# A change to a kernel

A Trainium2 kernel in raw Bass. Each change is traced through the code before it is run; then its result is given, and at the end why.

## The inputs

From the reference program:

~~~python
kernel_name = 'mk_gnn_resnorm_d2_gnn_r32_97d25c'
~~~

The reference program's inputs, by name, type and shape:

~~~text
x: float32 [3125, 256]
src: int32 [50000]
dst: int32 [50000]
edge_weight: float32 [50000]
L0_gnn_W: float32 [512, 256]
L0_gnn_b: float32 [256]
L1_gnn_Wl0: float32 [256, 256]
L1_gnn_Wr0: float32 [256, 256]
L1_gnn_att0: float32 [8, 32]
L1_gnn_b0: float32 [256]
L1_gnn_Wl1: float32 [256, 256]
L1_gnn_Wr1: float32 [256, 256]
L1_gnn_att1: float32 [8, 32]
L1_gnn_b1: float32 [256]
~~~

## The kernel

This version passes the check below. Parts that the changes do not touch are left out, as marked.

~~~python
import concourse.bass as bass
from concourse import mybir
from contextlib import ExitStack
FP32 = mybir.dt.float32
BF16 = mybir.dt.bfloat16
I32 = mybir.dt.int32
ALU = mybir.AluOpType
ACT = mybir.ActivationFunctionType
AX = mybir.AxisListType.X
P = 128
N, D, H, E = 3125, 256, 8, 50000
C = D // H
NT = -(-N // P)
NP = NT * P
# ... lines 15 to 20 left out
NI = -(-2 * PAIRS // G) * G
NG = NI // G
# ... lines 23 to 31 left out
XW = D + H
RW = D + 2 * H
# ... lines 34 to 38 left out
PIECES = 5
SLOPE = 0.2
EPS = 1e-5
LAST_EDGES = E - (P - 1) * EB
class Chain:
    def __init__(self, eng, sem, base=0):
        self.eng, self.sem, self.n = eng, sem, base
# ... lines 46 to 49 left out
def build(nc, x, src, dst, edge_weight, W0, b0, gat, out):
    top = ExitStack()
    def sb(name, shape, dt):
        return top.enter_context(nc.sbuf_tensor(name, shape, dt))
# ... lines 54 to 59 left out
    def piece(k):
        return slice(k * (NT // PIECES), (k + 1) * (NT // PIECES))
# ... lines 62 to 74 left out
        def sem(name):
            sems.append(nc.alloc_semaphore(name=f"s{k}_{name}"))
            return sems[-1]
        ps = lambda name, shape: ctx.enter_context(nc.psum_tensor(f"p{k}_{name}", shape, FP32))
        return ctx, sem, ps
    with top:
# ... lines 81 to 89 left out
        tab_d = dram("gather_table", [NP + 1, XW], FP32)
# ... lines 91 to 94 left out
        ident = sb("ident", [P, P], FP32)
# ... lines 96 to 98 left out
        X = sb("X", [P, NT * D], FP32)
        Xv = X[:, :].rearrange("p (t d) -> p t d", d=D)
# ... lines 101 to 103 left out
        ACC = node[:, 0:NT * RW].rearrange("p (t w) -> p t w", t=NT)
        TARGET = node[:, NT * RW:].rearrange("p (t w) -> p t w", t=NT)
        SUP = node[:, 0:NT * D].rearrange("p (t d) -> p t d", t=NT)
        WGT = node[:, NT * RW:NT * RW + NI]
# ... lines 108 to 115 left out
        OWN = sb("OWN", [P, NT, H], FP32)
        LBC = sb("LBC", [P, 4, G * P], BF16)
        OHT = sb("OHT", [P, 2, G * P], FP32)
# ... lines 119 to 121 left out
        ctx, sem, ps = stage()
        with ctx:
# ... lines 124 to 172 left out
            consts, chain = sem("consts"), sem("chain")
# ... lines 174 to 180 left out
            rows_in, rows_ready, pos_in, skips_ready = sem("rows_in"), sem("rows_ready"), sem("pos_in"), sem("skips_ready")
# ... lines 182 to 363 left out
                def _(act):
                    act.wait_ge(pad_set, 2)
                    load_edges(act, SIi, src, src_in)
                    for k, col in enumerate((NLOC[:, :], None, WGT, RESET, END[:, :])):
                        if col is not None:
                            act.wait_ge(trans, k + 1)
                            act.activation(col, psum_tr[k % 4][:, 0:NI], ACT.Copy).then_inc(evac_act, 1)
# ... lines 371 to 398 left out
        ctx, sem, ps = stage()
        with ctx:
# ... lines 401 to 417 left out
            with nc.Block() as block:
                @block.sync
                def _(sp):
                    for q in range(NG):
                        if q >= 4:
                            sp.wait_ge(hot_ready, q - 3)
                        sp.dma_start(LBC[:, q % 4, :], locals_of(q)).then_inc(loc_in[q % 4], 16)
                        if q == 40:
                            sp.wait_ge(edge_ready, 1)
                            sp.dma_start(tab_d[NP:NP + 1, :], NO_EDGE).then_inc(lines_stored, 16)
                            sp.wait_ge(lines_ready, 1)
                            sp.dma_start(line_d[:, :], LINES).then_inc(lines_stored, 16)
                    sp.wait_ge(lines_stored, 32)
# ... lines 431 to 492 left out
                def _(act):
                    for q in range(NG):
# ... lines 495 to 498 left out
                        for g in range(G):
                            i = G * q + g
                            ins = act.activation(U[:, q % 4, g, 0:D], expd[q % 2][:, g // 2, (g % 2) * D:(g % 2 + 1) * D], ACT.Copy,
                                                 scale=WGT[:, i:i + 1])
# ... lines 503 to 509 left out
                def _(pool):
                    for q in range(NG):
                        pool.wait_ge(u_ready, q + 1)
                        pool.nop(nofuse=True)
                        for g in range(G):
                            i = G * q + g
                            pool.indirect_dma_start(sup_d[:, :], bass.IndirectOffsetOnAxis(POSI[:, i:i + 1], 0), U[:, q % 4, g, :], None,
                                                    bounds_check=EP - 1, oob_is_err=False).then_inc(scattered[q % 4], 16)
                    for s in range(4):
                        pool.wait_ge(scattered[s], 64 * len(range(s, NG, 4)))
        ctx, sem, ps = stage()
        with ctx:
# ... lines 522 to 524 left out
            rows_in = [sem(f"rows_in{k}") for k in range(4)]
# ... lines 526 to 539 left out
                def _(sp):
                    def one(v, s, turn, past):
                        j = sp.value_load(JROW[0:1, bass.ds(v, 1)], min_val=0, max_val=NJ)
                        m = group_of(v - j, EB // G - 1)
                        if past == 4:
                            sp.wait_ge(sum_ready, v - 3)
                        sp.dma_start(U[:, s], sup_rows[bass.ds(m, 1)].rearrange("a p g w -> (a p) g w")).then_inc(rows_in[s], 16)
                    visits(sp, one)
                @block.gpsimd
                def _(pool):
                    pool.memset(SUP, 0.0).then_inc(cleared, 1)
# ... lines 551 to 576 left out
                def _(pe):
                    def one(v, s, turn, past):
                        pe.wait_ge(hot_ready, v + 1)
                        if past == 4:
                            pe.wait_ge(added, v - 3)
                        for g in range(G):
                            ins = pe.matmul(sums[s][:, 0:D], OH[:, s % 2, g, :], U[:, s, g, 0:D], start=(g == 0), stop=(g == G - 1))
                        ins.then_inc(sum_ready, 1)
                    visits(pe, one)
        WB = sb("WB", [P, 4 * D], FP32)
        VEC = sb("VEC", [P, 3, D], FP32)
        STATS = sb("STATS", [P, NT, 8], FP32)
        MOM = sb("MOM", [P, NT, 2], FP32)
        RSTD = sb("RSTD", [P, NT, 2], FP32)
        x1_d = dram("x1", [NP, D], FP32)
        X1 = gath[:, 0:NT * D].rearrange("p (t d) -> p t d", d=D)
# ... lines 593 to 606 left out
        def layernorm(dve, moments, rooted, chain, count, normed, summed=None):
# ... lines 608 to 623 left out
        ctx, sem, ps = stage()
        with ctx:
            psum_t = [ps(f"t{k}", [P, 512]) for k in range(2)]
            psum_o = [ps(f"o{k}", [P, 512]) for k in range(2)]
            w_in, copied, transposed, evacuated, product, chain, moments, rooted, normed, stored = (
                sem("w_in"), sem("copied"), sem("transposed"), sem("evacuated"), sem("product"), sem("chain"),
                sem("moments"), sem("rooted"), sem("normed"), sem("stored"))
# ... lines 631 to 633 left out
                def _(sp):
                    sp.dma_start(WB[:, :].rearrange("p (k n) -> p k n", k=4), W0.rearrange("(k p) n -> p k n", p=P)).then_inc(w_in, 16)
                    sp.dma_start(VEC[:, 0, :], b0.rearrange("(a n) -> a n", a=1).broadcast_to([P, D])).then_inc(w_in, 16)
                    for k in range(PIECES):
                        sp.wait_ge(normed, k + 1)
                        sp.dma_start(x1_d[:, :].rearrange("(t p) d -> p t d", p=P)[:, piece(k)], Xv[:, piece(k)]).then_inc(stored, 16)
                    sp.wait_ge(stored, 16 * PIECES)
                @block.gpsimd
                def _(pool):
                    def one(t, s, turn):
                        if past(t, 4):
                            pool.wait_ge(transposed, t - 3)
                        pool.tensor_copy(XS[:, s, 0:D].unsqueeze(1), Xv[:, bass.ds(t, 1), :])
                        pool.tensor_copy(XS[:, s, D:2 * D].unsqueeze(1), SUP[:, bass.ds(t, 1), :]).then_inc(copied, 1)
                    lagged(pool, one, 0)
                @block.scalar
                def _(act):
                    def one(t, s, turn):
                        act.wait_ge(transposed, t + 1)
                        if past(t, 2):
                            act.wait_ge(product, t - 1)
                        act.activation(XT[:, s % 2, :], psum_t[s % 2][:, :], ACT.Copy).then_inc(evacuated, 1)
                    lagged(act, one, 0)
                    act.wait_ge(moments, 1)
                    act.activation(RSTD[:, :, 0], MOM[:, :, 1], ACT.Sqrt).then_inc(rooted, 1)
# ... lines 659 to 681 left out
                def _(dve):
                    dve.wait_ge(w_in, 32)
                    def one(q, s, turn):
                        s = s % 2
                        link = Chain(dve, chain, 2 * q)
                        dve.wait_ge(product, q + 1)
                        link(dve.tensor_tensor(O[:, s, :], psum_o[s][:, 0:D], VEC[:, 0, :], ALU.add))
                        dve.wait_ge(transposed, q + 1)
                        link(dve.scalar_tensor_tensor(Xv[:, bass.ds(q, 1), :], O[:, s, :].unsqueeze(1), 0.0, Xv[:, bass.ds(q, 1), :], ALU.max, ALU.add))
                    lagged(dve, one, 0)
                    layernorm(dve, moments, rooted, chain, 2 * NT, normed)
        Wl, Wr, att = gat[0][0:3]
        ctx, sem, ps = stage()
        with ctx:
            psum_t = [ps(f"t{k}", [P, 512]) for k in range(2)]
            psum_o = [ps(f"o{k}", [P, 512]) for k in range(2)]
            w_in, copied, transposed, evacuated, product, att_ready, rows_copied = (
                sem("w_in"), sem("copied"), sem("transposed"), sem("evacuated"), sem("product"), sem("att_ready"), sem("rows_copied"))
            lin_ready, z_ready, sums_ready, linear, relu_ready, self_ready = (
                sem("lin_ready"), sem("z_ready"), sem("sums_ready"), sem("linear"), sem("relu_ready"), sem("self_ready"))
            rows_stored = [sem(f"rows_stored{k}") for k in range(4)]
            def part(at, n):
                return gath[:, 12 * D + at:12 * D + at + n]
            LR = part(0, 8 * XW).rearrange("p (s k w) -> p s k w", s=4, k=2)
            LIN = part(8 * XW, D)
            ZR = part(8 * XW + D, 2 * D).rearrange("p (s w) -> p s w", s=2)
            S8 = part(8 * XW + 3 * D, H)
            with nc.Block() as block:
                @block.sync
                def _(sp):
                    WBv = WB[:, :].rearrange("p (k n) -> p k n", k=2)
                    sp.dma_start(WBv[:, :, 0:D], Wl.rearrange("(k p) n -> p k n", p=P)).then_inc(w_in, 16)
                    sp.dma_start(WBv[:, :, D:2 * D], Wr.rearrange("(k p) n -> p k n", p=P)).then_inc(w_in, 16)
                    sp.dma_start(VEC[:, 2, :], att.rearrange("h c -> (h c)").rearrange("(a n) -> a n", a=1).broadcast_to([P, D])).then_inc(w_in, 16)
                    def one(t, s, turn):
                        sp.wait_ge(linear, t + 1)
                        sp.dma_start(tab_d[bass.ds(P * t, P), :], LR[:, s, 0, 0:XW]).then_inc(rows_stored[s], 16)
                    lagged(sp, one, 0)
                    for s in range(4):
                        sp.wait_ge(rows_stored[s], 16 * len(range(s, NT, 4)))
                @block.gpsimd
                def _(pool):
                    def copy(t, s):
                        if past(t, 4):
                            pool.wait_ge(transposed, t - 3)
                        pool.tensor_copy(XS[:, s, 0:D].unsqueeze(1), Xv[:, bass.ds(t, 1), :]).then_inc(copied, 1)
# ... lines 728 to 777 left out
                def _(dve):
# ... lines 779 to 783 left out
                    def one(t, s, turn):
                        now, prev = exists(t), past(t, 1)
                        o = (s - 1) % 4
                        if now:
# ... lines 788 to 793 left out
                            dve.tensor_tensor(ZR[:, s % 2, :], LR[:, s, 0, 0:D], LR[:, s, 1, 0:D], ALU.add).then_inc(z_ready, 1)
                        if prev:
# ... lines 796 to 799 left out
                            dve.tensor_reduce(S8, ZR[:, o % 2, :].rearrange("p (h c) -> p h c", c=C), AX, ALU.add).then_inc(sums_ready, 1)
                        if now:
                            dve.wait_ge(lin_ready, t + 1)
                            dve.tensor_reduce(LR[:, s, 0, D:D + H], LIN.rearrange("p (h c) -> p h c", c=C), AX, ALU.add).then_inc(linear, 1)
                            dve.wait_ge(z_ready, t + 1)
                            dve.scalar_tensor_tensor(ZR[:, s % 2, :], ZR[:, s % 2, :], 0.0, VEC[:, 2, :], ALU.max, ALU.mult).then_inc(relu_ready, 1)
                        if prev:
# ... lines 807 to 812 stand in the diff
                expd = [ps(f"expd{k}", [P, 2, 512]) for k in range(2)]
                sums = [ps(f"sums{k}", [P, 512]) for k in range(2)]
                turned = ps("turned", [P, 512])
                factors = ps("factors", [P, 512])
# ... lines 817 to 822 left out
                def own_buf(name, shape):
                    return ctx.enter_context(nc.sbuf_tensor(f"{name}{layer}", shape, FP32))
# ... lines 825 to 834 left out
                BOTH = line[0:1, 0:2 * (NEXT + 2)].rearrange("p (b w) -> p b w", b=2)[:, :, 0:KX].rearrange("p b (h k) -> p b h k", h=H)[:, :, :, 0:K]
                ENDS = line[0:1, 2 * NEXT + 4:2 * NEXT + 4 + 2 * P]
                DROP = line[0:1, 2 * NEXT + 4 + 2 * P:2 * NEXT + 4 + 2 * P + H]
                def by_head(a):
# ... lines 839 to 845 stand in the diff
                by_row, ends_ready, in_rows, carried, copied, grow_ready = (
                    sem("by_row"), sem("ends_ready"), sem("in_rows"), sem("carried"), sem("copied"), sem("grow_ready"))
                handed, maxima, final, shifted, exps, grown, risen = (
                    sem("handed"), sem("maxima"), sem("final"), sem("shifted"), sem("exps"), sem("grown"), sem("risen"))
                near, hots, by_pool, by_dve, summed, added, chain, set_up = (
                    sem("near"), sem("hots"), sem("by_pool"), sem("by_dve"), sem("summed"), sem("added"), sem("chain"), sem("set_up"))
                STEPS = NG + LAG + WG + 1
                def groups(u):
                    return min(WG, NG - WG * u)
# ... lines 855 to 868 left out
                with nc.Block() as block:
                    @block.sync
                    def _(sp):
# ... lines 872 to 875 left out
                        def ahead(sp):
                            sp.dma_start(VEC[:, 0, :], bias.rearrange("(a n) -> a n", a=1).broadcast_to([P, D])).then_inc(next_in, 16)
                            if layer < len(gat) - 1:
                                Wl, Wr, att = gat[layer + 1][0:3]
                                WBv = WB[:, :].rearrange("p (k n) -> p k n", k=2)
                                sp.dma_start(WBv[:, :, 0:D], Wl.rearrange("(k p) n -> p k n", p=P)).then_inc(next_in, 16)
                                sp.dma_start(WBv[:, :, D:2 * D], Wr.rearrange("(k p) n -> p k n", p=P)).then_inc(next_in, 16)
                                sp.dma_start(VEC[:, 1, :], att.rearrange("h c -> (h c)").rearrange("(a n) -> a n", a=1).broadcast_to([P, D])).then_inc(next_in, 16)
                        for q in range(NG):
                            if q == NG // 2:
                                ahead(sp)
                            if q % WG == 0 and q:
                                lines(q // WG - 1)
                            if q >= 4:
# ... lines 890 to 896 stand in the diff
                            if q >= RING:
                                pool.wait_ge(summed, 2 * (q - RING + 1))
                            pool.nop(nofuse=True)
                            for g in range(G):
                                i = G * q + g
                                pool.indirect_dma_start(ROWS[:, i % (RING * G), 0:XW], None, tab_d[:, :],
                                                        bass.IndirectOffsetOnAxis(SRCI[:, i:i + 1], 0)).then_inc(gathered[q % RING], 16)
                        for q in range(NG + RING - 2):
                            a = q - RING + 2
                            if a >= 0:
                                pool.wait_ge(exps, 2 * (a // WG) + 2)
                                weigh(pool, a, 0, 2, slots(a, 0, 2)[:, :, D:XW]).then_inc(by_pool, 1)
                            if q < NG:
# ... lines 910 to 963 left out
                    def _(dve):
# ... lines 965 to 970 left out
                        def product(q):
# ... lines 972 to 974 left out
                            for k in range(2):
                                ins = dve.scalar_tensor_tensor(Tv[:, q % 2, 2 * k:2 * k + 2, :, 0:C].rearrange("p g h c -> p g h c"),
# ... lines 977 to 1009 left out
                        def shift(u):
# ... lines 1011 to 1015 left out
                            dve.tensor_tensor(SHIFTED[:, 0:n, :], SC[:, u % 2, :, 0:n].rearrange("p h k -> p k h"), TOP, ALU.subtract).then_inc(shifted, 1)
                            dve.tensor_tensor(at_chunk(u, n)[:, :, XW:RW], TOP, END[:, K * u:K * u + n].unsqueeze(2).broadcast_to([P, n, H]),
                                              ALU.mult).then_inc(shifted, 1)
                        def add_sum(a, k, tiles):
# ... lines 1020 to 1023 left out
                            dve.tensor_tensor(ACC[:, bass.ds(j, 1), :], ACC[:, bass.ds(j, 1), :], sums[k][:, 0:RW].unsqueeze(1), ALU.add).then_inc(added, 1)
                        def grow(u, tile):
                            R = ACC[:, bass.ds(tile, 1), 0:D].rearrange("p a (h c) -> p (a h) c", h=H)
                            S = ACC[:, bass.ds(tile, 1), D:XW].rearrange("p a h -> p (a h)")
                            dve.wait_ge(grown, u + 1)
# ... lines 1029 to 1037 stand in the diff
                            if t < NG:
                                product(t)
                            if u is not None:
                                ends(u)
                            if t < NG:
# ... lines 1043 to 1045 left out
                            if 1 <= a <= NG:
                                add_sum(a - 1, 0, tiles)
                            if 0 <= a < NG:
# ... lines 1049 to 1062 left out
                    def _(act):
# ... lines 1064 to 1077 left out
                        def own(a):
# ... lines 1079 to 1111 left out
                        for t in range(STEPS):
# ... lines 1113 to 1125 left out
                            if 0 <= a < NG:
# ... lines 1127 to 1131 left out
                            u = chunk_at(t, 2)
                            if u is not None:
                                rise(u)
                                factor(u)
# ... lines 1136 to 1220 stand in the diff
                            def evacuate(t):
                                act.wait_ge(transposed, t + 1)
                                if t >= 2:
                                    act.wait_ge(product, t - 1)
                                act.activation(XT[:, t % 2, 0:D], psum_t[t % 2][:, 0:D], ACT.Copy).then_inc(evacuated, 1)
# ... lines 1226 to 1257 stand in the diff
                                pe.wait_ge(evacuated, t + 1)
                                if t >= 2:
                                    pe.wait_ge(lin_copied, t - 1)
                                for k in range(2):
                                    pe.matmul(psum_o[t % 2][:, :], XT[:, t % 2, k * P:(k + 1) * P], WB[:, 2 * k * D:2 * (k + 1) * D],
                                              start=(k == 0), stop=(k == 1))
                                for k in range(2):
                                    ins = pe.matmul(psum_l[t % 2][:, 0:H], XT[:, t % 2, k * P:(k + 1) * P], WA[:, k, :],
                                                    start=(k == 0), stop=(k == 1))
                                ins.then_inc(product, 1)
# ... lines 1268 to 1387 stand in the diff
    import numpy as np
    import concourse.bacc as bacc
    from concourse.bass_utils import run_bass_kernel_spmd as run
    nc = bacc.Bacc("TRN2", target_bir_lowering=False, num_devices=1)
    arrays, ins = {}, []
    for name in _INS:
        a = np.ascontiguousarray(inputs[name])
        arrays[f"in_{name}"] = a
        ins.append(nc.dram_tensor(f"in_{name}", a.shape, mybir.dt.from_np(a.dtype), kind="ExternalInput").ap())
    out = nc.dram_tensor("out_0", (N, D), FP32, kind="ExternalOutput").ap()
    gat = [ins[6:10], ins[10:14]]
    build(nc, *ins[:6], gat, out)
    r = run(nc, [arrays], core_ids=[0])
    return r.results[0]["out_0"]
~~~

## The check

Each version is built for the chip and then run in the instruction-level simulator with its race detector on. The run must end, and the outputs must be finite and agree with the reference within bounds. A version can fail by a data race, a semaphore race, a deadlock, NaN or inf, wrong values, a read of memory that it has not written, or a refusal by the build. The simulator fills memory that was never written with NaN and refuses most reads of bytes that still belong to an earlier tile.

## Change 1, to the kernel above

~~~diff
--- before.py
+++ after.py
@@ -807,6 +807,8 @@
                             dve.wait_ge(sums_ready, t)
                             dve.tensor_tensor(OWN[:, bass.ds(t - 1, 1), :], S8.unsqueeze(1), LR[:, o, 0, D:D + H].unsqueeze(1), ALU.add).then_inc(self_ready, 1)
                     lagged(dve, one, 1)
+        XL = TARGET
+        WA = sb("WA", [P, 2 * H], FP32)[:, :].rearrange("p (k h) -> p k h", k=2)
         for layer, (_, _, _, bias) in enumerate(gat):
             ctx, sem, ps = stage()
             with ctx:
@@ -839,7 +841,7 @@
                     return a.rearrange("p (h k) -> p h k", h=H)
                 loc_in = [sem(f"loc_in{k}") for k in range(4)]
                 line_in = [sem(f"line_in{k}") for k in range(2)]
-                next_in = sem("next_in")
+                next_in, rows_back = sem("next_in"), sem("rows_back")
                 gathered = [sem(f"gathered{k}") for k in range(RING)]
                 hot_t, expanded, lin_ready, weighted, scored = (
                     sem("hot_t"), sem("expanded"), sem("lin_ready"), sem("weighted"), sem("scored"))
@@ -890,7 +892,10 @@
                                 sp.wait_ge(hot_t, q - 3)
                             sp.dma_start(LBC[:, q % 4, :], locals_of(q)).then_inc(loc_in[q % 4], 16)
                         lines(NW - 1)
+                        sp.wait_ge(expanded, NG)
+                        sp.dma_start(XL, tab_d[0:NP, 0:D].rearrange("(t p) d -> p t d", p=P)).then_inc(rows_back, 16)
                         sp.wait_ge(next_in, 64 if layer < len(gat) - 1 else 16)
+                        sp.wait_ge(rows_back, 16)
                     @block.gpsimd
                     def _(pool):
                         def gather(q):
@@ -1029,9 +1034,21 @@
                             dve.wait_ge(added, 2 * WG * u)
                             dve.tensor_tensor(R, R, GROW[:, :].unsqueeze(2).broadcast_to([P, H, C]), ALU.mult)
                             link(dve.tensor_tensor(S, S, GROW[:, :], ALU.mult))
+                        def next_weights():
+                            WT = OHT[:, 0, :].rearrange("p (k d) -> p k d", k=2)
+                            dve.wait_ge(next_in, 64)
+                            dve.wait_ge(hot_t, NG)
+                            dve.wait_ge(expanded, NG)
+                            dve.tensor_scalar(VEC[:, 2, :], VEC[:, 1, :], 1.0 - SLOPE, None, ALU.mult)
+                            link(dve.tensor_scalar(VEC[:, 1, :], VEC[:, 1, :], SLOPE, None, ALU.mult))
+                            link(dve.tensor_tensor(WT, WB[:, :].rearrange("p (k n) -> p k n", k=2)[:, :, 0:D],
+                                                   VEC[:, 1, :].unsqueeze(1).broadcast_to([P, 2, D]), ALU.mult))
+                            dve.tensor_reduce(WA, WT.rearrange("p k (h c) -> p k h c", c=C), AX, ALU.add)
                         tiles = fresh = None
                         for t in range(STEPS):
                             a = t - LAG
+                            if layer < len(gat) - 1 and t == NG + 3:
+                                next_weights()
                             if 0 <= a < NG and a % WG == 0:
                                 fresh = tiles_of(dve, 2 * a, 2 * groups(a // WG))
                             u, v = chunk_at(t, 1), chunk_at(t, 2)
@@ -1136,85 +1153,95 @@
                                 exponent(u)
             ctx, sem, ps = stage()
             with ctx:
-                XL = TARGET
                 SW = work[:, 0:NT * H].rearrange("p (t h) -> p t h", h=H)
                 DN, SHARE, EDGE = [work[:, k * NT * H:(k + 1) * NT * H].rearrange("p (t h) -> p t h", h=H) for k in (1, 2, 3)]
-                top_ready, exps_ready, chain, gelu_in, gelu_ready = (
-                    sem("top_ready"), sem("exps_ready"), sem("chain"), sem("gelu_in"), sem("gelu_ready"))
-                rows_in = [sem(f"rows_in{k}") for k in range(PIECES)]
-                EACH = NT // PIECES
+                kept = ps("kept", [P, 512])
+                KEEP = kept[:, 0:NT * H].rearrange("p (t h) -> p t h", h=H)
+                consts = ps("consts", [P, 512])
+                BIAS, SLANT = consts[:, 0:D], consts[:, D:2 * D]
+                top_ready, exps_ready, chain, shares_ready, own_ready, gelu_in, gelu_ready = (
+                    sem("top_ready"), sem("exps_ready"), sem("chain"), sem("shares_ready"), sem("own_ready"), sem("gelu_in"), sem("gelu_ready"))
+                BORDER = (0, 2, 6, 12, 18, 25) if layer < len(gat) - 1 else (0, 4, 9, 14, 20, 25)
+                def span(k):
+                    return slice(BORDER[k], BORDER[k + 1])
+                def size(k):
+                    return BORDER[k + 1] - BORDER[k]
                 def by_head(a):
-                    return a.unsqueeze(3).broadcast_to([P, EACH, H, C])
+                    return a.unsqueeze(3).broadcast_to([P, a.shape[1], H, C])
                 def split(a):
                     return a.rearrange("p t (h c) -> p t h c", h=H)
-                def fetch(sp):
-                    for k in range(PIECES):
-                        sp.dma_start(XL[:, piece(k)], tab_d[0:NP, 0:D].rearrange("(t p) d -> p t d", p=P)[:, piece(k)]).then_inc(rows_in[k], 16)
                 def shares(dve, link):
                     link(dve.tensor_scalar(DN, ACC[:, :, D:D + H], 0.0, -BIG, ALU.is_equal, ALU.mult))
                     link(dve.tensor_tensor(EDGE, ACC[:, :, XW:RW], DN, ALU.add))
                     link(dve.tensor_tensor(DN, EDGE, OWN[:, :, :], ALU.max))
                     dve.tensor_tensor(EDGE, EDGE, DN, ALU.subtract)
                     dve.tensor_tensor(SW, OWN[:, :, :], DN, ALU.subtract).then_inc(top_ready, 1)
+                    dve.tensor_copy(BIAS, VEC[:, 0, :])
                     dve.wait_ge(exps_ready, 1)
                     link(dve.tensor_tensor(DN, ACC[:, :, D:D + H], EDGE, ALU.mult))
                     link(dve.tensor_tensor(DN, DN, SW, ALU.add))
                     link(dve.tensor_scalar(DN, DN, 1e-16, None, ALU.max))
                     link(dve.reciprocal(DN, DN))
-                    dve.tensor_tensor(SHARE, SW, DN, ALU.mult)
-                    link(dve.tensor_tensor(EDGE, EDGE, DN, ALU.mult))
-                def merge(dve, link, k, part):
-                    Y = XL[:, piece(k)]
-                    A = ACC[:, piece(k), 0:D]
-                    if part == 0:
-                        link(dve.tensor_tensor(split(A), split(A), by_head(EDGE[:, piece(k)]), ALU.mult))
-                    if part == 1:
-                        dve.wait_ge(rows_in[k], 16)
-                        link(dve.tensor_tensor(split(Y), split(Y), by_head(SHARE[:, piece(k)]), ALU.mult))
-                    if part == 2:
-                        link(dve.tensor_tensor(Y, Y, A, ALU.add))
-                    if part == 3:
-                        dve.tensor_tensor(Y, Y, VEC[:, 0, :].unsqueeze(1).broadcast_to([P, EACH, D]), ALU.add).then_inc(gelu_in, 1)
+                    dve.tensor_tensor(SHARE, SW, DN, ALU.mult).then_inc(shares_ready, 1)
+                    link(dve.tensor_tensor(KEEP, EDGE, DN, ALU.mult))
+                def kept_part(dve, link, k):
+                    A = ACC[:, span(k), 0:D]
+                    link(dve.tensor_tensor(split(A), split(A), by_head(KEEP[:, span(k)]), ALU.mult))
+                def merge(dve, link, k):
+                    Y = XL[:, span(k)]
+                    dve.wait_ge(own_ready, k + 1)
+                    link(dve.tensor_tensor(Y, Y, ACC[:, span(k), 0:D], ALU.add))
+                    dve.tensor_tensor(Y, Y, BIAS.unsqueeze(1).broadcast_to([P, size(k), D]), ALU.add).then_inc(gelu_in, 1)
+                def own_parts(pool):
+                    pool.wait_ge(shares_ready, 1)
+                    for k in range(PIECES):
+                        Y = XL[:, span(k)]
+                        pool.tensor_tensor(split(Y), split(Y), by_head(SHARE[:, span(k)]), ALU.mult).then_inc(own_ready, 1)
                 def exponents(act):
                     act.wait_ge(top_ready, 1)
                     act.activation(EDGE, EDGE, ACT.Exp)
                     act.activation(SW, SW, ACT.Exp).then_inc(exps_ready, 1)
                 def gelu(act, k):
                     act.wait_ge(gelu_in, k + 1)
-                    act.activation(XL[:, piece(k)], XL[:, piece(k)], ACT.Gelu).then_inc(gelu_ready, 1)
+                    act.activation(XL[:, span(k)], XL[:, span(k)], ACT.Gelu).then_inc(gelu_ready, 1)
                 if layer < len(gat) - 1:
                     psum_t = [ps(f"t{k}", [P, 512]) for k in range(2)]
                     psum_o = [ps(f"o{k}", [P, 512]) for k in range(2)]
                     psum_l = [ps(f"l{k}", [P, 512]) for k in range(2)]
-                    weights_ready, x_ready, transposed, evacuated, product, rows_copied, lin_copied, target_copied = (
-                        sem("weights_ready"), sem("x_ready"), sem("transposed"), sem("evacuated"), sem("product"),
+                    x_ready, transposed, evacuated, product, rows_copied, lin_copied, target_copied = (
+                        sem("x_ready"), sem("transposed"), sem("evacuated"), sem("product"),
                         sem("rows_copied"), sem("lin_copied"), sem("target_copied"))
                     z_ready, weighted, self_ready = sem("z_ready"), sem("weighted"), sem("self_ready")
-                    rows_stored = [sem(f"rows_stored{k}") for k in range(4)]
-                    WBv = WB[:, :].rearrange("p (k n) -> p k n", k=2)
+                    DEEP = 6
+                    rows_stored = [sem(f"rows_stored{k}") for k in range(DEEP)]
                     def part(at, n):
                         return gath[:, 12 * D + at:12 * D + at + n]
-                    LR = part(0, 8 * XW).rearrange("p (s k w) -> p s k w", s=4, k=2)
-                    ZR = part(8 * XW, 2 * XW).rearrange("p (s h c) -> p s h c", s=2, h=H)
-                    WT = part(10 * XW, 2 * D)
-                    WA = part(10 * XW + 2 * D, 2 * H).rearrange("p (k h) -> p k h", k=2)
+                    LR = part(0, 2 * DEEP * XW).rearrange("p (s k w) -> p s k w", s=DEEP, k=2)
+                    ZR = part(2 * DEEP * XW, DEEP * XW).rearrange("p (s h c) -> p s h c", s=DEEP, h=H)
+                    def heads(a):
+                        return a.rearrange("p (h c) -> p h c", c=C)
                     with nc.Block() as block:
                         @block.sync
                         def _(sp):
-                            fetch(sp)
                             for t in range(NT):
                                 sp.wait_ge(lin_copied, t + 1)
-                                sp.dma_start(tab_d[P * t:P * t + P, :], LR[:, t % 4, 0, 0:XW]).then_inc(rows_stored[t % 4], 16)
-                            for s in range(4):
-                                sp.wait_ge(rows_stored[s], 16 * len(range(s, NT, 4)))
+                                sp.dma_start(tab_d[P * t:P * t + P, :], LR[:, t % DEEP, 0, 0:XW]).then_inc(rows_stored[t % DEEP], 16)
+                            for s in range(DEEP):
+                                sp.wait_ge(rows_stored[s], 16 * len(range(s, NT, DEEP)))
                         @block.gpsimd
                         def _(pool):
+                            own_parts(pool)
                             for t in range(NT):
-                                if t % EACH == 0:
-                                    pool.wait_ge(gelu_in, t // EACH + 1)
-                                    pool.memset(ACC[:, piece(t // EACH)], 0.0)
                                 pool.wait_ge(rows_copied, t + 1)
-                                pool.tensor_copy(TARGET[:, t, :], LR[:, t % 4, 1, 0:D]).then_inc(target_copied, 1)
+                                if t >= DEEP:
+                                    pool.wait_ge(self_ready, t - DEEP + 1)
+                                pool.tensor_tensor(ZR[:, t % DEEP, :, 0:C], heads(LR[:, t % DEEP, 0, 0:D]), heads(LR[:, t % DEEP, 1, 0:D]),
+                                                   ALU.add).then_inc(z_ready, 1)
+                                pool.tensor_copy(TARGET[:, t, :], LR[:, t % DEEP, 1, 0:D]).then_inc(target_copied, 1)
+                                if t + 1 in BORDER:
+                                    k = BORDER.index(t + 1) - 1
+                                    pool.wait_ge(gelu_in, k + 1)
+                                    pool.memset(ACC[:, span(k)], 0.0)
                         @block.scalar
                         def _(act):
                             exponents(act)
@@ -1226,32 +1253,32 @@
                             gelu(act, 0)
                             evacuate(0)
                             for t in range(NT):
-                                k = t // EACH
                                 if t + 1 < NT:
                                     evacuate(t + 1)
                                 act.wait_ge(product, t + 1)
-                                if t >= 4:
-                                    act.wait_ge(rows_stored[t % 4], 16 * (t // 4))
-                                    act.wait_ge(target_copied, t - 3)
-                                    act.wait_ge(z_ready, t - 3)
-                                act.activation(LR[:, t % 4, :, 0:D], psum_o[t % 2][:, :].rearrange("p (k d) -> p k d", k=2), ACT.Copy).then_inc(rows_copied, 1)
-                                if t >= 2:
-                                    act.wait_ge(self_ready, t - 1)
-                                act.activation(ZR[:, t % 2, :, C], psum_l[t % 2][:, 0:H], ACT.Copy)
-                                act.activation(LR[:, t % 4, 0, D:XW], psum_l[t % 2][:, 0:H], ACT.Copy).then_inc(lin_copied, 1)
-                                if t % EACH == 2 and k + 1 < PIECES:
-                                    gelu(act, k + 1)
+                                if t >= DEEP:
+                                    act.wait_ge(rows_stored[t % DEEP], 16 * (t // DEEP))
+                                    act.wait_ge(target_copied, t - DEEP + 1)
+                                    act.wait_ge(z_ready, t - DEEP + 1)
+                                act.activation(LR[:, t % DEEP, :, 0:D], psum_o[t % 2][:, :].rearrange("p (k d) -> p k d", k=2), ACT.Copy).then_inc(rows_copied, 1)
+                                if t >= DEEP:
+                                    act.wait_ge(self_ready, t - DEEP + 1)
+                                act.activation(ZR[:, t % DEEP, :, C], psum_l[t % 2][:, 0:H], ACT.Copy)
+                                act.activation(LR[:, t % DEEP, 0, D:XW], psum_l[t % 2][:, 0:H], ACT.Copy).then_inc(lin_copied, 1)
+                                for k in range(1, PIECES):
+                                    if t == BORDER[k - 1] + (2 if k > 1 else 0):
+                                        gelu(act, k)
                         @block.tensor
                         def _(pe):
                             def transpose(t):
-                                pe.wait_ge(x_ready, t // EACH + 1)
+                                if t in BORDER:
+                                    pe.wait_ge(x_ready, BORDER.index(t) + 1)
                                 if t >= 2:
                                     pe.wait_ge(evacuated, t - 1)
                                 for k in range(2):
                                     ins = pe.transpose(psum_t[t % 2][:, k * P:(k + 1) * P], Xv[:, t, k * P:(k + 1) * P], ident[:, :])
                                 ins.then_inc(transposed, 1)
                             transpose(0)
-                            pe.wait_ge(weights_ready, 1)
                             for t in range(NT):
                                 if t + 1 < NT:
                                     transpose(t + 1)
@@ -1268,120 +1295,123 @@
                         @block.vector
                         def _(dve):
                             link = Chain(dve, chain)
-                            def weights():
-                                dve.tensor_scalar(VEC[:, 2, :], VEC[:, 1, :], 1.0 - SLOPE, None, ALU.mult)
-                                link(dve.tensor_scalar(VEC[:, 1, :], VEC[:, 1, :], SLOPE, None, ALU.mult))
-                                link(dve.tensor_tensor(WT.rearrange("p (k d) -> p k d", k=2), WBv[:, :, 0:D],
-                                                       VEC[:, 1, :].unsqueeze(1).broadcast_to([P, 2, D]), ALU.mult))
-                                dve.tensor_reduce(WA, WT.rearrange("p (k h c) -> p k h c", k=2, c=C), AX, ALU.add).then_inc(weights_ready, 1)
                             def residual(k):
                                 dve.wait_ge(gelu_ready, k + 1)
-                                dve.tensor_tensor(Xv[:, piece(k)], Xv[:, piece(k)], XL[:, piece(k)], ALU.add).then_inc(x_ready, 1)
+                                dve.tensor_tensor(Xv[:, span(k)], Xv[:, span(k)], XL[:, span(k)], ALU.add).then_inc(x_ready, 1)
                             def own(t):
                                 dve.wait_ge(weighted, t + 1)
                                 dve.wait_ge(lin_copied, t + 1)
-                                dve.tensor_reduce(OWN[:, t, :], ZR[:, t % 2], AX, ALU.add).then_inc(self_ready, 1)
-                            shares(dve, link)
-                            for p in range(4):
-                                merge(dve, link, 0, p)
-                            weights()
-                            residual(0)
-                            for t in range(NT):
-                                k, i = t // EACH, t % EACH
-                                s = t % 4
-                                dve.wait_ge(rows_copied, t + 1)
-                                if t >= 2:
-                                    dve.wait_ge(self_ready, t - 1)
-                                Zt = ZR[:, t % 2, :, 0:C]
-                                dve.tensor_tensor(Zt, LR[:, s, 0, 0:D].rearrange("p (h c) -> p h c", c=C),
-                                                  LR[:, s, 1, 0:D].rearrange("p (h c) -> p h c", c=C), ALU.add).then_inc(z_ready, 1)
-                                if k + 1 < PIECES:
-                                    for p in {0: (0,), 1: (1, 2), 2: (3,)}.get(i, ()):
-                                        merge(dve, link, k + 1, p)
-                                    if i == 3:
-                                        residual(k + 1)
+                                dve.tensor_reduce(OWN[:, t, :], ZR[:, t % DEEP], AX, ALU.add).then_inc(self_ready, 1)
+                            def tile(t):
+                                Zt = ZR[:, t % DEEP, :, 0:C]
+                                dve.wait_ge(z_ready, t + 1)
+                                dve.scalar_tensor_tensor(Zt, Zt, 0.0, heads(SLANT), ALU.max, ALU.mult).then_inc(weighted, 1)
                                 if t:
                                     own(t - 1)
-                                dve.wait_ge(z_ready, t + 1)
-                                dve.scalar_tensor_tensor(Zt, Zt, 0.0, VEC[:, 2, :].rearrange("p (h c) -> p h c", c=C), ALU.max, ALU.mult).then_inc(weighted, 1)
+                            dve.tensor_copy(SLANT, VEC[:, 2, :])
+                            shares(dve, link)
+                            kept_part(dve, link, 0)
+                            merge(dve, link, 0)
+                            kept_part(dve, link, 1)
+                            residual(0)
+                            merge(dve, link, 1)
+                            kept_part(dve, link, 2)
+                            residual(1)
+                            for k in range(PIECES):
+                                if k + 2 < PIECES:
+                                    merge(dve, link, k + 2)
+                                for t in range(BORDER[k], BORDER[k] + 2):
+                                    tile(t)
+                                if k + 3 < PIECES:
+                                    kept_part(dve, link, k + 3)
+                                if k + 2 < PIECES:
+                                    residual(k + 2)
+                                for t in range(BORDER[k] + 2, BORDER[k + 1]):
+                                    tile(t)
                             own(NT - 1)
                 else:
-                    psum_x = [ps(f"x{k}", [P, 512]) for k in range(4)]
+                    sums_x = [ps(f"x{k}", [P, 512]) for k in range(6)]
                     x1_in = [sem(f"x1_in{k}") for k in range(PIECES)]
-                    joined, copied, moments, rooted, normed, stored = (
-                        sem("joined"), sem("copied"), sem("moments"), sem("rooted"), sem("normed"), sem("stored"))
+                    joined, moments, rooted, turned_over, normed, stored = (
+                        sem("joined"), sem("moments"), sem("rooted"), sem("turned_over"), sem("normed"), sem("stored"))
+                    DEEP = 12
+                    def joint(t):
+                        return sums_x[t // 2 % 6][:, t % 2 * D:(t % 2 + 1) * D]
                     with nc.Block() as block:
                         @block.sync
                         def _(sp):
-                            fetch(sp)
                             for k in range(PIECES):
-                                sp.dma_start(X1[:, piece(k)], x1_d[:, :].rearrange("(t p) d -> p t d", p=P)[:, piece(k)]).then_inc(x1_in[k], 16)
+                                sp.dma_start(X1[:, span(k)], x1_d[:, :].rearrange("(t p) d -> p t d", p=P)[:, span(k)]).then_inc(x1_in[k], 16)
                             for k in range(PIECES):
-                                sp.wait_ge(normed, k + 1)
-                                t0, t1 = k * EACH, min((k + 1) * EACH, NT - 1)
+                                sp.wait_ge(normed, BORDER[k + 1])
+                                t0, t1 = BORDER[k], min(BORDER[k + 1], NT - 1)
                                 sp.dma_start(out[t0 * P:t1 * P, :].rearrange("(t p) d -> p t d", p=P), Xv[:, t0:t1, :]).then_inc(stored, 16)
                             sp.dma_start(out[(NT - 1) * P:N, :], Xv[0:TAIL, NT - 1, :]).then_inc(stored, 16)
                             sp.wait_ge(stored, 16 * (PIECES + 1))
+                        @block.gpsimd
+                        def _(pool):
+                            own_parts(pool)
                         @block.scalar
                         def _(act):
-                            def copy(t):
-                                act.wait_ge(joined, t + 1)
-                                act.activation(Xv[:, t, :], psum_x[t % 4][:, 0:D], ACT.Copy).then_inc(copied, 1)
+                            def root(k):
+                                act.wait_ge(moments, k + 1)
+                                act.activation(RSTD[:, span(k), 0], MOM[:, span(k), 1], ACT.Sqrt).then_inc(rooted, 1)
+                            def scale(k):
+                                act.wait_ge(turned_over, k + 1)
+                                for t in range(BORDER[k], BORDER[k + 1]):
+                                    act.activation(Xv[:, t, :], joint(t), ACT.Identity, bias=MOM[:, t, 1:2], scale=RSTD[:, t, 1:2]).then_inc(normed, 1)
                             exponents(act)
-                            for k in range(PIECES + 2):
-                                if k < PIECES:
-                                    gelu(act, k)
-                                if 1 <= k <= PIECES:
-                                    for t in range((k - 1) * EACH, k * EACH):
-                                        copy(t)
-                                if k >= 2:
-                                    own = slice((k - 2) * EACH, (k - 1) * EACH)
-                                    act.wait_ge(moments, k - 1)
-                                    act.activation(RSTD[:, own, 0], MOM[:, own, 1], ACT.Sqrt).then_inc(rooted, 1)
+                            gelu(act, 0)
+                            gelu(act, 1)
+                            gelu(act, 2)
+                            root(0)
+                            root(1)
+                            scale(0)
+                            gelu(act, 3)
+                            scale(1)
+                            gelu(act, 4)
+                            for k in (2, 3, 4):
+                                root(k)
+                                scale(k)
                         @block.tensor
                         def _(pe):
                             for t in range(NT):
-                                if t % EACH == 0:
-                                    pe.wait_ge(x1_in[t // EACH], 16)
-                                if t >= 4:
-                                    pe.wait_ge(copied, t - 3)
-                                pe.matmul(psum_x[t % 4][:, 0:D], ident[:, :], Xv[:, t, :], start=True, stop=False)
-                                pe.matmul(psum_x[t % 4][:, 0:D], ident[:, :], X1[:, t, :], start=False, stop=False)
-                                pe.wait_ge(gelu_ready, t // EACH + 1)
-                                pe.matmul(psum_x[t % 4][:, 0:D], ident[:, :], XL[:, t, :], start=False, stop=True).then_inc(joined, 1)
+                                if t in BORDER:
+                                    k = BORDER.index(t)
+                                    pe.wait_ge(x1_in[k], 16)
+                                if t >= DEEP:
+                                    pe.wait_ge(normed, t - DEEP + 1)
+                                pe.matmul(joint(t), ident[:, :], Xv[:, t, :], start=True, stop=False)
+                                pe.matmul(joint(t), ident[:, :], X1[:, t, :], start=False, stop=False)
+                                pe.wait_ge(gelu_ready, k + 1)
+                                pe.matmul(joint(t), ident[:, :], XL[:, t, :], start=False, stop=True).then_inc(joined, 1)
                         @block.vector
                         def _(dve):
                             link = Chain(dve, chain)
-                            def stats(k):
-                                for t in range(k * EACH, (k + 1) * EACH):
-                                    dve.wait_ge(copied, t + 1)
-                                    ins = dve.bn_stats(STATS[:, t, 0:6], Xv[:, t, :])
-                                return ins
-                            shares(dve, link)
                             def moments_of(k):
-                                link(stats(k))
-                                for t in range(k * EACH, (k + 1) * EACH):
+                                for t in range(BORDER[k], BORDER[k + 1]):
+                                    dve.wait_ge(joined, t + 1)
+                                    ins = dve.bn_stats(STATS[:, t, 0:6], joint(t))
+                                link(ins)
+                                for t in range(BORDER[k], BORDER[k + 1]):
                                     ins = dve.bn_aggr(MOM[:, t, :], STATS[:, t, 0:6])
                                 link(ins)
-                                own = slice(k * EACH, (k + 1) * EACH)
-                                dve.tensor_scalar(MOM[:, own, 1], MOM[:, own, 1], EPS, None, ALU.add).then_inc(moments, 1)
-                            def scale(k):
-                                own = slice(k * EACH, (k + 1) * EACH)
+                                dve.tensor_scalar(MOM[:, span(k), 1], MOM[:, span(k), 1], EPS, None, ALU.add).then_inc(moments, 1)
+                            def turn_over(k):
                                 dve.wait_ge(rooted, k + 1)
-                                link(dve.reciprocal(RSTD[:, own, 1], RSTD[:, own, 0]))
-                                for t in range(k * EACH, (k + 1) * EACH):
-                                    ins = dve.tensor_scalar(Xv[:, t, :], Xv[:, t, :], MOM[:, t, 0:1], RSTD[:, t, 1:2], ALU.subtract, ALU.mult)
-                                ins.then_inc(normed, 1)
+                                link(dve.reciprocal(RSTD[:, span(k), 1], RSTD[:, span(k), 0]))
+                                dve.scalar_tensor_tensor(MOM[:, span(k), 1], MOM[:, span(k), 0], -1.0, RSTD[:, span(k), 1], ALU.mult, ALU.mult).then_inc(turned_over, 1)
+                            shares(dve, link)
                             for k in range(PIECES):
-                                for p in range(4):
-                                    merge(dve, link, k, p)
+                                kept_part(dve, link, k)
+                                merge(dve, link, k)
+                                if k >= 1:
+                                    moments_of(k - 1)
                                 if k >= 2:
-                                    scale(k - 2)
-                                if k:
-                                    moments_of(k - 1)
-                            scale(PIECES - 2)
+                                    turn_over(k - 2)
                             moments_of(PIECES - 1)
-                            scale(PIECES - 1)
+                            turn_over(PIECES - 2)
+                            turn_over(PIECES - 1)
 _INS = ['x', 'src', 'dst', 'edge_weight', 'L0_gnn_W', 'L0_gnn_b', 'L1_gnn_Wl0', 'L1_gnn_Wr0', 'L1_gnn_att0', 'L1_gnn_b0',
         'L1_gnn_Wl1', 'L1_gnn_Wr1', 'L1_gnn_att1', 'L1_gnn_b1']
 def kernel(**inputs):
~~~

### Trace

1. Hunks in order.
 - Hunk 1: XL = TARGET moves above the layer loop, and WA becomes its own SBUF tensor [P, 16] FP32.
 - Hunk 2: a new semaphore `rows_back` in the edge stage.
 - Hunk 3: sync loads XL from `tab_d` after `expanded` reaches NG, then waits `rows_back` 16.
 - Hunk 4: `next_weights` on the vector engine at t == NG + 3, touching VEC 1 and 2, `OHT[:, 0, :]`, WB and WA.
 - Hunk 5: the merge stage gets PSUM `kept` and `consts`, uneven BORDER pieces, pool `own_parts`, and DEEP = 6 slots for LR and ZR. The pool now makes Z and the scalar engine's gelu places change.
 - Hunk 6: transposes wait on `x_ready` by BORDER.
 - Hunk 7: a new vector schedule. The last layer gets six joint banks, moments read from PSUM, and the final scale on the scalar engine.

2. Does the XL load overwrite TARGET while it is read? Sync waits `sp.wait_ge(expanded, NG)` before the DMA. The lines that increment `expanded` are left out, so the count per group is not visible. `tab_d` is only read in this stage by the printed gathers. The block ends with `sp.wait_ge(rows_back, 16)`, so the data has landed before the merge stage.

3. Is `next_weights` ordered? `next_in` collects four DMAs in layer 0 (bias, Wl, Wr, att), which is 64. VEC 2 is rewritten at t = NG + 3, while `product(t)` is issued only for t < NG on the same engine. WT is [P, 2, 256], and one OHT slot has G*P elements. `scattered` waits 64 per group, so G = 4 and a slot is 512 elements: an exact fit. The read of VEC 1 by WT and the read of WT by the reduce both follow a `link`. WA is read in the next stage.

4. PSUM count. Layer 0 uses kept, consts, t0, t1, o0, o1, l0, l1: eight banks. The last layer uses kept, consts and six `sums_x`: eight banks. NT*H = 25*8 = 200 columns and 2*D = 512 columns both fit. The Trainium skill's PSUM page allows one PSUM tensor input to a VectorE instruction; KEEP, BIAS and SLANT are each paired with an SBUF operand. GpSimd's operands (XL, SHARE, LR, ZR, TARGET, ACC) are all SBUF.

5. In layer 0's merge stage `gath` now reaches 12*256 + 12*264 + 6*264 = 7824 FP32 per partition, against 6240 before. The allocation of `gath` is left out, so this cannot be totalled.

6. The merge stage's waits, layer 0, BORDER = (0, 2, 6, 12, 18, 25). The scalar engine issues gelu(k) at `t == BORDER[k - 1] + (2 if k > 1 else 0)`: gelu(1) at t = 0, gelu(2) at t = 4, gelu(3) at t = 8, gelu(4) at t = 14. Each comes at the end of its iteration, after that iteration's waits. The vector engine runs kept 0, merge 0, kept 1, residual 0, merge 1, kept 2, residual 1, and then the k loop.

7. First trip. residual(0) needs `gelu_ready` 1, and gelu(0) stands before the scalar loop. residual(1) needs `gelu_ready` 2: scalar iteration t = 0 needs tiles 0 and 1 transposed, which `x_ready` 1 allows, and merge(1) has given `gelu_in` 2. In vector k = 0, merge(2) comes first, then tile(0) and tile(1). tile(1) needs `rows_copied` 2, hence transpose(2) with `x_ready` 2, which residual(1) gave. residual(2) needs gelu(2) at t = 4, and no t below 6 waits on `self_ready`. This trip goes through.

8. Vector k = 1: merge(3), tile(2), tile(3), kept 4, residual(3). residual(3) needs `gelu_ready` 4, that is gelu(3) at scalar t = 8. Iteration 8 runs `act.wait_ge(self_ready, t - DEEP + 1)`, which is 3. `own(t - 1)` runs inside `tile(t)`, so after tile(3) own(0), own(1) and own(2) are done and `self_ready` is 3. It is met with nothing to spare. Then tile(4) and tile(5) follow.

9. Vector k = 2: BORDER[2] = 6. merge(4) gives `gelu_in` 5, then tile(6) and tile(7) run. own(6) is the last one done, so `self_ready` = 7. k + 3 = 5 gives no kept part, and k + 2 = 4 gives residual(4), which waits `dve.wait_ge(gelu_ready, 5)`. That is gelu(4), at the end of scalar iteration 14. Can the scalar engine get there?
 - t = 12 waits `self_ready` 7: met.
 - t = 13 waits `self_ready` 13 - 6 + 1 = 8.
 - t = 14 would wait for 9.
 Value 8 comes from own(7), which is inside tile(8). tile(8) is issued in `for t in range(BORDER[k] + 2, BORDER[k + 1])`, after residual(4) on the same vector queue.

10. Is there another source for `self_ready` or `gelu_ready`? `self_ready` is incremented only by the `tensor_reduce` in `own`, on the vector engine; the final `own(NT - 1)` stands after the loop. `gelu_ready` is incremented only in `gelu`, on the scalar engine, and scalar program order puts gelu(4) behind iteration 13's wait. ScalarE and VectorE queues are strict FIFO by the Trainium skill, so neither engine can step past its wait. The cycle is: vector at residual(4) waits for gelu(4); scalar at t = 13 waits for own(7); own(7) is behind residual(4).

11. Could the scalar engine stop earlier for some other reason, or could this point be missed? Transposes of tiles 12 to 17 need `x_ready` 4, given by residual(3), so evacuate(13) and evacuate(14) proceed. For t = 12, `target_copied` 7 and `z_ready` 7 come from pool t = 6, whose own wait is `self_ready` 1. The pool's memset at t = 11 waits `gelu_in` 3, already given. Nothing supplies the missing count, and the cycle does not depend on timing.

12. Remaining places, briefly. The pool's memset of ACC span k waits `gelu_in` k + 1, which follows merge(k)'s reads. In the last layer, `joint(t)` reuses a half-bank after `normed` t - 11, with twelve halves. For PE t = 12 that is `normed` 1, from scale(0). scale(0) needs turn_over(0), which vector k = 2 issues after moments_of(1). moments_of(1) needs tiles 4 to 8, below twelve, so no stop shows there. Two halves of one bank may be touched by PE and by a reader at once: PE at t = 13 writes the bank of joint(12) and joint(1). Its order against readers of the neighbouring half is a possible collision, but this stage comes after the stop.

13. Weighing. The circular wait in layer 0's merge stage is certain on every schedule, between vector residual(4) and scalar t = 13. The half-bank sharing of the last layer is later and only possible. The unseen size of `gath` could bring a build refusal, but no printed line shows it. The forecast is a hang: the simulator should stop with the scalar, vector, pool, tensor and sync engines all waiting.

Verdict before the run: it deadlocks (chance of passing: 4 in 100).

### Result

The version deadlocked.

~~~text
DeadlockException: Deadlock detected!
simulate(): machine quiescent with 11 timeline(s) still parked — deadlock:
  Core 0: DVE waits for ACT, ACT waits for DVE.
  The program has branches, so an instruction said to be still to come may never run.
  Core 0: DVE is stuck at I-21911 (TensorTensor, kernel.py:1300): s7_gelu_ready (Sem106) is 4 and must be >= 5. ACT I-21475 (Activation, kernel.py:1206) would add 1, but comes 9 instructions after I-21461, where ACT is stuck.
  Core 0: ACT is stuck at I-21461 (Activation, kernel.py:1266): s7_self_ready (Sem116) is 7 and must be >= 8. DVE I-21916 (TensorReduce, kernel.py:1304) would add 1, but comes 3 instructions after I-21911, where DVE is stuck; 17 more instructions would add to it.
  Core 0: PL is stuck at I-21269 (TensorTensor, kernel.py:1238): s7_self_ready (Sem116) is 7 and must be >= 8. DVE I-21916 (TensorReduce, kernel.py:1304) would add 1, but comes 3 instructions after I-21911, where DVE is stuck; 17 more instructions would add to it.
~~~

## Trying a fix

Steps 9 and 10 found this. DVE I-21911 is residual(4), at s7_gelu_ready 4 of 5; ACT I-21461 is iteration 13, at s7_self_ready 7 of 8; PL I-21269 needs the same 8. The repair issues each later gelu two iterations sooner, so gelu(4) precedes that wait.

~~~diff
--- before.py
+++ after.py
@@ -1267,5 +1267,5 @@
                                 act.activation(LR[:, t % DEEP, 0, D:XW], psum_l[t % 2][:, 0:H], ACT.Copy).then_inc(lin_copied, 1)
                                 for k in range(1, PIECES):
-                                    if t == BORDER[k - 1] + (2 if k > 1 else 0):
+                                    if t == BORDER[k - 1]:
                                         gelu(act, k)
                         @block.tensor
~~~

gelu(4) now follows scalar iteration 12, whose `self_ready` count of 7 comes from own(6) inside tile(7), before residual(4). The margin is exact. gelu(2) at t = 2 and gelu(3) at t = 6 need merge(2) and merge(3), which the vector queue reaches through residual(1) and residual(2). No buffer or count grows. The last layer counts through without a circular wait, but has not run yet; its shared half-banks are the main remaining risk. Chance of passing: 82 in 100.

The patched version failed with a data race.

~~~text
PsumBankConflict: PSUM bank conflict (core 0): DVE READ(p9_x0) and the earlier PE WRITE(p9_x0) both use PSUM bank 2, partitions 0-31, and nothing orders them: the earlier instruction is PE instruction #4061 and engine DVE is only synchronized with PE instructions through #4058. Two engines may not access one 2048-byte PSUM bank within the same 32-partition quadrant at the same time, reads included and whether or not their bytes overlap (here partitions 0-127 on PE and 0-127 on DVE): the bank is one single-ported RAM per partition and the hardware does not arbitrate. On trn2 the NEFF runs to completion and NRT reports TRAINIUM_NC_ERROR_TYPE_PSUM_COLLISION (NRT_EXEC_COMPLETED_WITH_ERR, code 1004), a colliding read can return corrupted data and a colliding Activation or DVE write is mostly dropped; measured for every pairing of a PE write, an Activation read or write and a DVE read or write in one block, clean across quadrants and across banks. Order the two with a semaphore wait, or put them on different banks. (neuron-cc's scheduler fences such pairs, in a pass concourse does not run;
~~~

### A second try, on top of the first

The first fault is gone: the run is past both merge-stage waits and stops in the last layer. Step 12 named this half-bank sharing as possible. p9_x0 is `sums_x[0]`, which holds joint(0) and joint(1). Each tile takes three matmuls, so `dve.wait_ge(joined, t + 1)` at t = 0 orders DVE only through PE #4058, the end of tile 0. PE #4061 closes tile 1 in the same bank. Hunk 7's packing of two tiles per bank set this off. The message is cut at its end. The slip also stands at reuse: PE at t = 12 waits for `normed` 1 while ACT may still read joint(1). Both waits must cover the pair, so `joined` is rounded up, capped at NT for the lone tile 24, and `normed` counts both earlier tiles.

~~~diff
--- before.py
+++ after.py
@@ -1381,5 +1381,5 @@
                                     pe.wait_ge(x1_in[k], 16)
                                 if t >= DEEP:
-                                    pe.wait_ge(normed, t - DEEP + 1)
+                                    pe.wait_ge(normed, t // 2 * 2 - DEEP + 2)
                                 pe.matmul(joint(t), ident[:, :], Xv[:, t, :], start=True, stop=False)
                                 pe.matmul(joint(t), ident[:, :], X1[:, t, :], start=False, stop=False)
@@ -1391,5 +1391,5 @@
                             def moments_of(k):
                                 for t in range(BORDER[k], BORDER[k + 1]):
-                                    dve.wait_ge(joined, t + 1)
+                                    dve.wait_ge(joined, min(t // 2 * 2 + 2, NT))
                                     ins = dve.bn_stats(STATS[:, t, 0:6], joint(t))
                                 link(ins)
~~~

Readers now start after both tiles of a bank are written, and PE reuses a bank after both are normalized. Tiles 8 and 9 straddle spans: moments_of(1) needs `joined` 10, hence gelu(2), which merge(2) already allows. scale(1) follows moments_of(2) through `turned_over`, so ACT and DVE stay apart there. PE needs `normed` 8 by tile 19 and 14 at tile 24, which scale(1) and scale(2) give. A later numeric or race fault remains possible. Chance of passing: 87 in 100.

The patched version passed the check.

The last run confirms both repairs together; nothing was run on a chip. The two patches together cure both faults: gelu(4) now stands before iteration 13's wait, and each bank of two tiles is handed over whole. Some overlap is given up: `moments_of(1)` must wait for tile 9 of the next span, hence for gelu(2). Iteration 12 before gelu(4) is correct but has no slack: it needs `self_ready` 7 and is given exactly 7 before `residual(4)`.

## Why change 1 failed

Two rules decide the case. First, strict FIFO queues, from the Trainium skill's tensor page: what a wait asks for must not stand behind another wait for something that the waiting engine issues only later. The old spacing kept that. At `if i == 3`, `residual(k + 1)` came with `self_ready` at 5k + 2, and scalar iteration 5k + 2, which issued the gelu, asked for 5k + 1. Hunks 6 and 7, with the `BORDER` and `DEEP` of hunk 5, broke it for gelu(4). Moving the gelu alone is enough when it follows iteration 12, because the vector engine then passes `residual(4)` and reaches own(7).

Second, the PSUM page forbids two engines in one bank and quadrant at once, whatever bytes they touch. Before the change each tile had its own bank in `psum_x[t % 4]`, and waits on `joined` and `copied` for one tile covered it. With two tiles in a bank they did not.

A chip would hang on the first fault; on the second the run could end with status 1004 and wrong data.

The trace in hindsight. The forecast was right, and steps 9 and 10 decided it; the trace did not name Pool's wait for the same count. One slip, in step 1: it puts "the scalar engine's gelu places change" under hunk 5, but that loop is in hunk 6, which starts at line 1226.

Steps 2 and 5 rest on left-out lines (`expanded`, the size of `gath`), and the build accepted the patched version. Step 12 looked for the half-bank collision at reuse, with PE at t = 13. The run after the first try reported it already at first use, when PE writes joint(1) while the vector engine may read joint(0). Step 13's "only possible" was too weak. The patched version waits for the pair on both sides.

To carry over. When a ring of slots makes a producer wait on a consumer's count, and that consumer's queue also waits for something the producer issues later, count at each such wait how many slots the consumer has freed by then. When two tiles share a PSUM bank and a quadrant, the waits that order two engines' accesses to that bank must cover both tiles.
